# A change to a kernel

A Trainium2 kernel in Tile for eight cores. Each change is traced through the code before it is run; then its result is given, and at the end why.

## The inputs

From the reference program:

~~~python
kernel_name = 'mk_prb_d1_jaxref_r8_3ff0d7'
~~~

The reference program's inputs, by name, type and shape, before any split over the cores:

~~~text
L0_attn_x: bfloat16 [2, 1024, 128]
L0_attn_Wq: bfloat16 [128, 128]
L0_attn_bq: bfloat16 [128]
L0_attn_Wk: bfloat16 [128, 32]
L0_attn_bk: bfloat16 [32]
L0_attn_Wv: bfloat16 [128, 32]
L0_attn_bv: bfloat16 [32]
L0_attn_Wo: bfloat16 [128, 128]
L0_attn_bo: bfloat16 [128]
L0_ffn_Wg: bfloat16 [8, 128]
L0_ffn_W1: bfloat16 [8, 256, 128]
L0_ffn_b1: bfloat16 [8, 256]
L0_ffn_W2: bfloat16 [8, 256, 128]
L0_ffn_b2: bfloat16 [8, 256]
L0_ffn_W3: bfloat16 [8, 128, 256]
L0_ffn_b3: bfloat16 [8, 128]
~~~

## The kernel

This version passes the check below. Lines that stand in the diff are not repeated here, as marked.

~~~python
import math
import numpy as np
import concourse.bass as bass
import concourse.tile as tile
from concourse import mybir
from concourse.libnrt import (
    PhysicalAddress,
    get_dma_mask_from_physical,
    logical_to_physical_core_id,
)
BF = mybir.dt.bfloat16
F32 = mybir.dt.float32
F16 = mybir.dt.float16
U32 = mybir.dt.uint32
AF = mybir.ActivationFunctionType
OP = mybir.AluOpType
EPS = 1e-5
BIG = -30000.0
def input_shard_spec():
    return {"L0_attn_x": ("core_a", None, None)}
def _bf(a):
    import ml_dtypes
    return np.ascontiguousarray(a).astype(ml_dtypes.bfloat16)
def _constants():
    ident = np.eye(128, dtype=np.float32)
    permq = np.zeros((128, 4, 4, 32), np.float32)
    permk = np.zeros((128, 4, 32), np.float32)
    for g in range(4):
        for d in range(8):
            for j in range(4):
                col = (4 * g + j) * 8
                for s, src in enumerate((d, d ^ 1, d, d ^ 1)):
# ... lines 33 to 41 stand in the diff
    blob = np.concatenate(
        [
# ... lines 44 to 51 stand in the diff
    maskt = np.zeros((4, 4, 32, 128), np.float32)
    for c in range(4):
        for n in range(32):
            for p in range(128):
                if p > 4 * n + c:
                    maskt[c, :, n, p] = BIG
    maskt = maskt.reshape(4, 128, 128)
    freq = np.exp(-(np.arange(0, 8, 2, dtype=np.float32) / 8) * np.log(np.float32(10000.0))).astype(np.float32)
    def tables(pos, kind):
        ang = pos[None, :].astype(np.float32) * freq[:, None]
        cos, sin = np.cos(ang), np.sin(ang)
        out = np.zeros((4, 4, 8, len(pos)), np.float32)
        for s in range(4):
            rot = (s % 2 == 1) if kind == "q" else (s >= 2)
            for d in range(8):
                if rot:
                    out[:, s, d] = (-sin if d % 2 == 0 else sin)[d // 2]
                else:
                    out[:, s, d] = cos[d // 2]
# ... lines 71 to 368 stand in the diff
                lg = arm.logical
                r0 = lg - lg % 8
                r = lg % 8
                node = arm.node_id_4
                phys = lambda k: logical_to_physical_core_id(k, node, trn_type="TRN2")
                p0 = PhysicalAddress.from_phys(phys(r0), node_id=node)
                for t in range(2):
                    cc.remote_dma(
                        gath[:, t, r // 4, (r % 4) * 128 : (r % 4) * 128 + 128], fin[:, t, :],
                        remote_sem=recv, pid=p0.pnc, routing_id=p0.rid,
                        dma_engine_mask=get_dma_mask_from_physical(arm.pa.phys, p0.phys),
                    )
                if r == 0:
                    n = sum(bin(get_dma_mask_from_physical(phys(r0 + k), p0.phys)).count("1") for k in range(8))
                    cc.wait_inc(recv, 2 * n, acquire=[gath[:]])
        for t in range(2):
            nc.sync.dma_start(
                out=out[:, 512 * t : 512 * t + 512, :].rearrange("b (p c) d -> p b (c d)", c=4),
                in_=gath[:, t, :, :],
            )
~~~

## The check

Each version is built for the chip and then run in the instruction-level simulator with its race detector on. The run must end, and the outputs must be finite and agree with the reference within bounds. A version can fail by a data race, a semaphore race, a deadlock, NaN or inf, wrong values, a read of memory that it has not written, or a refusal by the build. The simulator fills memory that was never written with NaN and refuses most reads of bytes that still belong to an earlier tile. Tile gives a tile its slot at its first write; tiles of one tag take their slots in the order in which the code first writes them, while other ready work may be reordered; a deadlock over slots is found when the kernel is built. The race detector takes semaphore waits and drains, with what follows from them, as order. Queue order serves between TensorE's matmuls and transposes, except in the row-tile case below; on another engine it does not order a compute instruction's write after an earlier compute instruction's read, whatever the distance. It also counts as data races, when nothing orders them, two engines on one PSUM bank and 32-partition quadrant, reads included; two matmuls from different row tiles of one tiling mode into one bank and quadrant; and two Pool instructions in which different Q7 cores both read or both write the same 16 partitions, the cores being counted from each operand's start partition. A wait on an engine's compute instruction covers its earlier compute instructions. Most reads of SBUF or PSUM bytes last written under another tensor's name are refused, padding included.

## Change 1, to the kernel above

~~~diff
--- before.py
+++ after.py
@@ -33,9 +33,6 @@
                     permq[col + src, j, g, s * 8 + d] = 1.0
             for s, src in enumerate((d, d, d ^ 1, d ^ 1)):
                 permk[g * 8 + src, g, s * 8 + d] = 1.0
-    sel = np.zeros((128, 128), np.float32)
-    for g in range(4):
-        sel[32 * g + 8, 32 * g : 32 * g + 32] = 1.0
     imask = np.zeros((4, 32, 4, 32), np.float32)
     for n in range(32):
         imask[:, n, :, n] = 1.0
@@ -44,8 +41,8 @@
             ident,
             permq.reshape(128, 512),
             permk.reshape(128, 128),
-            sel,
             imask.reshape(128, 128),
+            np.tile(np.arange(8, dtype=np.float32)[None], (128, 1)),
         ],
         axis=1,
     )
@@ -71,298 +68,332 @@
         return out.reshape(128, len(pos))
     csk = tables(np.arange(1024), "k").astype(np.float16)
     csq = np.stack([tables(np.arange(256) * 4 + c, "q") for c in range(4)]).astype(np.float16)
-    iota8 = np.tile(np.arange(8, dtype=np.float32)[None], (128, 1))
-    return _bf(blob), _bf(maskt), csk, csq, iota8
+    return _bf(blob), _bf(maskt), csk, csq
 def kernel(tc: tile.TileContext, ins: dict, outs: list) -> None:
     nc = tc.nc
     A = lambda k: ins["L0_attn_" + k]
     Fn = lambda k: ins["L0_ffn_" + k]
     out = outs[0]
-    blob_d, maskt_d, csk_d, csq_d, iota_d = [nc.inline_tensor(a, name=f"kc{i}") for i, a in enumerate(_constants())]
+    blob_d, maskt_d, csk_d, csq_d = [nc.inline_tensor(a, name=f"kc{i}") for i, a in enumerate(_constants())]
     SC = 1.0 / math.sqrt(8.0)
+    ET = mybir.EngineType
     with (
         tc.sbuf_pool(name="c", bufs=1) as cp,
         tc.sbuf_pool(name="p", bufs=3) as pp,
-        tc.psum_pool(name="sc", bufs=3) as scp,
+        tc.psum_pool(name="sc", bufs=2) as scp,
+        tc.psum_pool(name="v", bufs=2) as vp,
         tc.psum_pool(name="o", bufs=1) as op_,
         tc.psum_pool(name="y", bufs=1) as yp,
         tc.tile_pool(name="d", bufs=1, space=bass.MemoryType.DRAM) as dp,
     ):
         def T(shape, dt, name):
             return cp.tile(shape, dt, name=name)
-        def PS(shape=(128, 2, 512), dt=F32, name="sc"):
+        def S2(name, shape=(128, 2, 512), dt=F32):
             return scp.tile(list(shape), dt, name=name, tag="sc")
+        def S1(name, shape=(128, 512), dt=F32):
+            return vp.tile(list(shape), dt, name=name, tag="v")
+        def mm(o, lhsT, rhs, start, stop):
+            nc.tensor.matmul(o, lhsT, rhs, start=start, stop=stop, skip_group_check=True)
         xq = T([128, 2, 128], BF, "xq")
-        xk = T([128, 8, 128], BF, "xk")
-        blob = T([128, 1024], BF, "blob")
+        xk = T([128, 2, 4, 128], BF, "xk")
+        blob = T([128, 904], BF, "blob")
         maskt = T([128, 128], BF, "maskt")
         csk = T([128, 1024], F16, "csk")
         csq = T([128, 256], F16, "csq")
-        iota8 = T([128, 8], F32, "iota8")
-        vec = T([48, 128], BF, "vec")
+        vec = T([128, 128], BF, "vec")
         wq = T([128, 128], BF, "wq")
         wk = T([128, 32], BF, "wk")
         wv = T([128, 32], BF, "wv")
-        wo = T([128, 4, 128], BF, "wo")
-        bvB = T([128, 32], BF, "bvB")
-        boB = T([128, 128], BF, "boB")
-        b3 = T([16, 2, 128], BF, "b3")
+        wo = T([128, 128], BF, "wo")
+        bcol = T([128, 2], BF, "bcol")
+        rows = T([1, 160], BF, "rows")
+        b3 = T([8, 128], BF, "b3")
         w1t = T([128, 1, 2048], BF, "w1t")
         w2t = T([128, 1, 2048], BF, "w2t")
         w3t = T([128, 2, 1024], BF, "w3t")
-        c_sp = nc.sync.snap(nc.sync.partition_id() % 4) if False else nc.sync.partition_id() % 4
-        x4 = A("x")[0].rearrange("(t p r) d -> p t (r d)", t=2, p=128, r=4)
-        nc.sync.dma_start(out=xq[:], in_=x4[:, :, bass.ds(c_sp * 128, 128)])
-        nc.scalar.dma_start(out=blob[:, 0:768], in_=blob_d[:, 0:768])
-        nc.sync.dma_start(out=xk[:], in_=A("x")[0].rearrange("(k p) d -> p k d", p=128))
-        nc.scalar.dma_start(out=wq[:], in_=A("Wq")[:, :])
-        nc.scalar.dma_start(out=wk[:], in_=A("Wk")[:, :])
-        nc.gpsimd.memset(vec[:], 0.0)
-        nc.gpsimd.dma_start(out=vec[0:16, :], in_=Fn("b1")[:, :].rearrange("e (f p) -> (e f) p", p=128))
-        nc.gpsimd.dma_start(out=vec[16:32, :], in_=Fn("b2")[:, :].rearrange("e (f p) -> (e f) p", p=128))
-        nc.gpsimd.dma_start(out=vec[32:40, :], in_=Fn("Wg")[:, :])
-        nc.gpsimd.dma_start(out=vec[40:41, :], in_=A("bq")[:].rearrange("(o d) -> o d", o=1))
-        nc.gpsimd.dma_start(out=vec[41:42, 0:32], in_=A("bk")[:].rearrange("(o d) -> o d", o=1))
-        nc.sync.dma_start_transpose(out=w1t[:], in_=Fn("W1")[:, :, :].rearrange("e f h -> (e f) h"))
-        nc.sync.dma_start_transpose(out=w2t[:], in_=Fn("W2")[:, :, :].rearrange("e f h -> (e f) h"))
-        nc.scalar.dma_start(out=wv[:], in_=A("Wv")[:, :])
-        nc.sync.dma_start(out=csq[:], in_=csq_d[bass.ds(c_sp, 1), :, :].rearrange("o p n -> p (o n)"))
-        nc.sync.dma_start(out=maskt[:], in_=maskt_d[bass.ds(c_sp, 1), :, :].rearrange("o p n -> p (o n)"))
-        nc.sync.dma_start(out=csk[:], in_=csk_d[:, :])
-        nc.gpsimd.dma_start(out=iota8[:], in_=iota_d[:, :])
-        nc.gpsimd.dma_start(out=blob[:, 768:1024], in_=blob_d[:, 768:1024])
-        nc.gpsimd.dma_start(out=bvB[:], in_=A("bv")[:].partition_broadcast(128))
-        nc.gpsimd.dma_start(out=boB[:], in_=A("bo")[:].partition_broadcast(128))
-        nc.gpsimd.memset(b3[:], 0.0)
-        for t in range(2):
-            nc.gpsimd.dma_start(out=b3[8 * t : 8 * t + 8, t, :], in_=Fn("b3")[:, :])
-        nc.gpsimd.memset(wo[:], 0.0)
-        for g in range(4):
-            nc.gpsimd.dma_start(
-                out=wo[32 * g : 32 * g + 8, :, :],
-                in_=A("Wo")[32 * g : 32 * g + 32, :].rearrange("(j d) c -> d j c", d=8),
-            )
-        nc.sync.dma_start_transpose(out=w3t[:], in_=Fn("W3")[:, :, :].rearrange("e h f -> (e h) f"))
+        wz = T([128, 512], BF, "wz")
+        mhalf = T([128, 4], F32, "mhalf")
+        ones = T([1, 128], BF, "ones")
+        vaug = T([128, 8, 4, 9], BF, "vaug")
+        gath = T([128, 2, 2, 512], BF, "gath")
+        PD = {(i, gp): T([128, 8, 128], BF, f"PD{i}{gp}") for i in (1, 2, 3) for gp in range(2)}
         ident = blob[:, 0:128]
         permq = blob[:, 128:640]
         permk = blob[0:32, 640:768]
-        sel = blob[:, 768:896]
-        imask = blob[:, 896:1024]
-        gath = T([128, 2, 2, 512], BF, "gath")
-        nc.gpsimd.memset(gath[:], 0.0)
-        vaug = T([128, 8, 4, 32], BF, "vaug")
-        nc.gpsimd.memset(vaug[:], 0.0)
-        nc.gpsimd.memset(vaug[:, :, :, 8:9], 1.0)
-        mhalf = T([128, 8], F32, "mhalf")
-        nc.gpsimd.memset(mhalf[:], -0.5)
-        pw = PS((128, 2, 512), BF, "pw")
-        nc.tensor.transpose(pw[:, 0, 0:128], wq[:], ident)
-        nc.tensor.transpose(pw[0:32, 0, 128:256], wk[:], ident)
-        nc.tensor.transpose(pw[:, 0, 256:304], vec[:], ident[0:48, 0:48])
-        wT = T([128, 128], BF, "wT")
-        wkT = T([32, 128], BF, "wkT")
-        vT = T([128, 48], F32, "vT")
-        vTb = T([128, 16], BF, "vTb")
-        nc.scalar.copy(wT[:], pw[:, 0, 0:128])
-        nc.scalar.copy(wkT[:], pw[0:32, 0, 128:256])
-        nc.vector.tensor_copy(vT[:], pw[:, 0, 256:304])
-        nc.vector.tensor_copy(vTb[:], pw[:, 0, 288:304])
-        wgT = vTb[:, 0:8]
-        pw2 = PS(name="pw2")
-        nc.tensor.matmul(pw2[:, 0, :], wT[:], permq, start=True, stop=True)
-        nc.tensor.matmul(pw2[:, 1, 0:128], wkT[:], permk, start=True, stop=True)
-        wqA = T([128, 4, 128], BF, "wqA")
-        wkA = T([128, 128], BF, "wkA")
-        nc.scalar.copy(wqA[:], pw2[:, 0, :].rearrange("p (j c) -> p j c", j=4))
-        nc.scalar.copy(wkA[:], pw2[:, 1, 0:128])
-        pb = PS(name="pb")
-        for j in range(4):
-            nc.tensor.matmul(pb[:, 0, j : j + 1], permq[:, j * 128 : j * 128 + 128], vTb[:, 8:9], start=(j == 0), stop=(j == 3), skip_group_check=True)
-        nc.tensor.matmul(pb[:, 1, 0:1], permk, vTb[0:32, 9:10], start=True, stop=True)
-        bA = T([128, 5], F32, "bA")
-        nc.vector.tensor_copy(bA[:, 0:4], pb[:, 0, 0:4])
-        nc.vector.tensor_copy(bA[:, 4:5], pb[:, 1, 0:1])
-        def layernorm(x, n, name, hi, lo=None):
-            st = T([128, n, 6], F32, name + "st")
-            mv = T([128, n, 2], F32, name + "mv")
-            ve = T([128, n], F32, name + "ve")
-            rs = T([128, n], F32, name + "rs")
-            for i in range(n):
-                nc.vector.bn_stats(st[:, i, :], x[:, i, :])
-                nc.vector.bn_aggr(mv[:, i, :], st[:, i, :])
-            nc.gpsimd.tensor_scalar(ve[:], mv[:, :, 1], EPS, None, OP.add)
-            nc.gpsimd.tensor_tensor(rs[:], ve[:], mhalf[:, 0:n], OP.pow)
-            for i in range(n):
-                if lo is None:
-                    nc.vector.tensor_scalar(hi[:, i, :], x[:, i, :], mv[:, i, 0:1], rs[:, i : i + 1], OP.subtract, OP.mult)
-                else:
-                    xf = T([128, 128], F32, name + f"f{i}")
-                    nc.vector.tensor_scalar(xf[:], x[:, i, :], mv[:, i, 0:1], rs[:, i : i + 1], OP.subtract, OP.mult)
-                    nc.vector.tensor_copy(hi[:, i, :], xf[:])
-                    nc.gpsimd.tensor_tensor(lo[:, i, :], xf[:], hi[:, i, :], OP.subtract)
-        xqn = T([128, 2, 128], BF, "xqn")
-        xql = T([128, 2, 128], BF, "xql")
-        layernorm(xq, 2, "q", xqn, xql)
-        pt = PS((128, 2, 1024), BF, "pt")
-        for t in range(2):
-            nc.tensor.transpose(pt[:, 0, t * 128 : t * 128 + 128], xqn[:, t, :], ident)
-        xqT = T([128, 2, 256], BF, "xqT")
-        nc.scalar.copy(xqT[:, 0, :], pt[:, 0, 0:256])
-        for t in range(2):
-            nc.tensor.transpose(pt[:, 1, t * 128 : t * 128 + 128], xql[:, t, :], ident)
-        nc.scalar.copy(xqT[:, 1, :], pt[:, 1, 0:256])
-        xkn = T([128, 8, 128], BF, "xkn")
-        layernorm(xk, 8, "k", xkn)
-        pq = PS((128, 4, 256), F32, "pq")
-        for j in range(4):
-            nc.tensor.matmul(pq[:, j, :], wqA[:, j, :], xqT[:, 0, :], start=(j % 2 == 0), stop=(j % 2 == 1), skip_group_check=True)
-        qA = T([128, 4, 256], BF, "qA")
-        for j in range(4):
-            nc.vector.scalar_tensor_tensor(qA[:, j, :], pq[:, j, :], bA[:, j : j + 1], csq[:], OP.add, OP.mult)
-        pg = PS(name="pg")
-        for t in range(2):
-            for k in range(2):
-                nc.tensor.matmul(pg[:, 0, 8 * t : 8 * t + 8], xqT[:, k, t * 128 : t * 128 + 128], wgT, start=(t == 0 and k == 0), stop=(t == 1 and k == 1), skip_group_check=True)
-        gout = T([128, 16], F32, "gout")
-        nc.vector.tensor_copy(gout[:], pg[:, 0, 0:16])
-        top = T([128, 2, 8], F32, "top")
-        tix = T([128, 2, 8], U32, "tix")
-        tif = T([128, 2, 2], F32, "tif")
-        th = T([128, 2], F32, "th")
-        wts = T([128, 2, 2], F32, "wts")
-        comb = T([128, 2, 8], F32, "comb")
-        cmb2 = T([128, 2, 8], F32, "cmb2")
-        combb = T([128, 16], BF, "combb")
-        for t in range(2):
-            nc.vector.max(top[:, t, :], gout[:, 8 * t : 8 * t + 8])
-            nc.vector.max_index(tix[:, t, :], top[:, t, :], gout[:, 8 * t : 8 * t + 8])
-        nc.vector.tensor_copy(tif[:], tix[:, :, 0:2])
-        df = T([128, 2], F32, "df")
-        nc.vector.tensor_tensor(df[:], top[:, :, 0], top[:, :, 1], OP.subtract)
-        nc.scalar.activation(th[:], df[:], AF.Tanh, scale=0.5)
-        nc.vector.tensor_scalar(wts[:, :, 0], th[:], 0.5, 0.5, OP.mult, OP.add)
-        nc.vector.tensor_scalar(wts[:, :, 1], th[:], -0.5, 0.5, OP.mult, OP.add)
-        for t in range(2):
-            nc.vector.tensor_scalar(comb[:, t, :], iota8[:], tif[:, t, 0:1], wts[:, t, 0:1], OP.is_equal, OP.mult)
-            nc.vector.tensor_scalar(cmb2[:, t, :], iota8[:], tif[:, t, 1:2], wts[:, t, 1:2], OP.is_equal, OP.mult)
-        nc.vector.tensor_tensor(combb[:].rearrange("p (t e) -> p t e", t=2), comb[:], cmb2[:], OP.add)
-        pc = PS((16, 2, 1024), BF, "pc")
-        nc.tensor.transpose(pc[:, 0, 0:128], combb[:], ident)
-        combT = T([16, 128], BF, "combT")
-        nc.vector.tensor_copy(combT[:], pc[:, 0, 0:128])
-        comb_d = dp.tile([16, 128], BF, name="comb_d")
-        nc.sync.dma_start(out=comb_d[:], in_=combT[:])
-        combB = T([128, 16, 128], BF, "combB")
-        nc.sync.dma_start(out=combB[:], in_=comb_d[:].rearrange("a b -> (a b)").partition_broadcast(128))
-        hT = T([128, 8, 2, 256], BF, "hT")
-        sT = T([128, 8, 2, 256], BF, "sT")
-        for e in range(8):
-            pe = PS(name="pe")
-            for half, w in ((0, w1t), (1, w2t)):
+        imask = blob[:, 768:896]
+        iota8 = blob[:, 896:904]
+        with tc.manual_schedule(engines={ET.PE, ET.Activation, ET.DVE, ET.Pool, ET.SP}):
+            nc.vector.memset(vec[:], 0.0)
+            nc.vector.memset(wz[:], 0.0)
+            nc.vector.memset(ones[:], 1.0)
+            nc.vector.memset(mhalf[:], -0.5)
+            c_ac = nc.scalar.partition_id() % 4
+            x4 = A("x")[0].rearrange("(t p r) d -> p t (r d)", t=2, p=128, r=4)
+            nc.scalar.dma_start(out=xq[:], in_=x4[:, :, bass.ds(c_ac * 128, 128)])
+            nc.gpsimd.dma_start(out=blob[:], in_=blob_d[:, :])
+            nc.sync.dma_start_transpose(out=w1t[:], in_=Fn("W1")[:, :, :].rearrange("e f h -> (e f) h"))
+            nc.scalar.dma_start(out=wq[:], in_=A("Wq")[:, :])
+            for t in range(2):
+                nc.scalar.dma_start(out=xk[:, t].rearrange("p r d -> p (r d)"), in_=x4[:, t, :])
+            nc.gpsimd.dma_start(out=vec[0:16, :], in_=Fn("b1")[:, :].rearrange("e (f p) -> (e f) p", p=128))
+            nc.gpsimd.dma_start(out=wk[:], in_=A("Wk")[:, :])
+            nc.gpsimd.dma_start(out=bcol[:, 0:1], in_=A("bq")[:].rearrange("(d o) -> d o", o=1))
+            nc.scalar.dma_start(out=csq[:], in_=csq_d[bass.ds(c_ac, 1), :, :].rearrange("o p n -> p (o n)"))
+            nc.gpsimd.dma_start(out=vec[32:40, :], in_=Fn("Wg")[:, :])
+            nc.scalar.dma_start(out=csk[:], in_=csk_d[:, :])
+            nc.gpsimd.dma_start(out=bcol[0:32, 1:2], in_=A("bk")[:].rearrange("(d o) -> d o", o=1))
+            nc.scalar.dma_start(out=wv[:], in_=A("Wv")[:, :])
+            nc.scalar.dma_start(out=maskt[:], in_=maskt_d[bass.ds(c_ac, 1), :, :].rearrange("o p n -> p (o n)"))
+            nc.sync.dma_start_transpose(out=w2t[:], in_=Fn("W2")[:, :, :].rearrange("e f h -> (e f) h"))
+            nc.sync.dma_start_transpose(out=w3t[:], in_=Fn("W3")[:, :, :].rearrange("e h f -> (e h) f"))
+            nc.sync.dma_start(out=wo[:], in_=A("Wo")[:, :])
+            nc.sync.dma_start(out=rows[:, 32:160], in_=A("bo")[:].rearrange("(o d) -> o d", o=1))
+            nc.sync.dma_start(out=b3[:], in_=Fn("b3")[:, :])
+            scr = T([1, 2], F32, "scr")
+            nc.vector.memset(scr[:], 0.0)
+            nc.scalar.activation(scr[:, 0:1], scr[:, 1:2], AF.Silu)
+            warm = op_.tile([128, 512], F32, name="warm", tag="o")
+            for i in range(9):
+                mm(warm[:], wz[:, 0:128], wz[:], True, True)
+            def ln_stats(x, n, name):
+                st = T([128, n, 6], F32, name + "st")
+                mv = T([128, n, 2], F32, name + "mv")
+                rs = T([128, n], F32, name + "rs")
+                for i in range(n):
+                    nc.vector.bn_stats(st[:, i, :], x[:, i, :])
+                for i in range(n):
+                    nc.vector.bn_aggr(mv[:, i, :], st[:, i, :])
+                ve = T([128, n], F32, name + "ve")
+                nc.vector.tensor_scalar(ve[:], mv[:, :, 1], EPS, None, OP.add)
+                nc.gpsimd.tensor_tensor(rs[:], ve[:], mhalf[:, 0:n], OP.pow)
+                return mv, rs
+            def ln_apply(dst, x, mv, rs, i):
+                nc.vector.tensor_scalar(dst, x[:, i, :], mv[:, i, 0:1], rs[:, i : i + 1], OP.subtract, OP.mult)
+            xqn = T([128, 2, 128], BF, "xqn")
+            xqf = T([128, 2, 128], F32, "xqf")
+            xql = T([128, 2, 128], BF, "xql")
+            xkn = T([128, 2, 4, 128], BF, "xkn")
+            qmv, qrs = ln_stats(xq, 2, "q")
+            nc.gpsimd.dma_start(out=vec[16:32, :], in_=Fn("b2")[:, :].rearrange("e (f p) -> (e f) p", p=128))
+            nc.gpsimd.dma_start(out=rows[:, 0:32], in_=A("bv")[:].rearrange("(o d) -> o d", o=1))
+            pw = S1("pw", (128, 1024), BF)
+            nc.tensor.transpose(pw[:, 0:128], wq[:], ident)
+            nc.tensor.transpose(pw[0:32, 128:256], wk[:], ident)
+            wT = T([128, 128], BF, "wT")
+            wkT = T([32, 128], BF, "wkT")
+            nc.scalar.copy(wT[:], pw[:, 0:128])
+            nc.scalar.copy(wkT[:], pw[0:32, 128:256])
+            pw2 = S2("pw2")
+            mm(pw2[:, 0, :], wT[:], permq, True, True)
+            mm(pw2[:, 1, 0:128], wkT[:], permk, True, True)
+            wqA = T([128, 512], BF, "wqA")
+            wkA = T([128, 128], BF, "wkA")
+            nc.scalar.copy(wqA[:], pw2[:, 0, :])
+            nc.scalar.copy(wkA[:], pw2[:, 1, 0:128])
+            for t in range(2):
+                ln_apply(xqn[:, t, :], xq, qmv, qrs, t)
+            kmv0, krs0 = ln_stats(xk[:, 0], 4, "k0")
+            pt = S1("pt", (128, 1024), BF)
+            for t in range(2):
+                nc.tensor.transpose(pt[:, t * 128 : t * 128 + 128], xqn[:, t, :], ident)
+            xqT = T([128, 256], BF, "xqT")
+            nc.scalar.copy(xqT[:], pt[:, 0:256])
+            sT = T([128, 8, 512], BF, "sT")
+            hT = T([128, 8, 512], BF, "hT")
+            h2 = T([128, 8, 512], BF, "h2")
+            def expert_mm(o, e, w, k):
+                mm(o, vec[:], ident[:, 16 * k + 2 * e : 16 * k + 2 * e + 2].unsqueeze(2).broadcast_to([128, 2, 256]), True, False)
                 for f in range(2):
-                    nc.tensor.matmul(
-                        pe[:, half, f * 256 : f * 256 + 256],
-                        w[:, 0, (e * 2 + f) * 128 : (e * 2 + f + 1) * 128],
-                        xqT[:, 0, :],
-                        start=(f == 0), stop=(f == 1), skip_group_check=True,
-                    )
-            for f in range(2):
-                nc.scalar.activation(sT[:, e, f, :], pe[:, 0, f * 256 : f * 256 + 256], AF.Silu, bias=vT[:, e * 2 + f : e * 2 + f + 1])
-                nc.vector.scalar_tensor_tensor(hT[:, e, f, :], pe[:, 1, f * 256 : f * 256 + 256], vT[:, 16 + e * 2 + f : 17 + e * 2 + f], sT[:, e, f, :], OP.add, OP.mult)
-        ptk = PS((128, 2, 1024), BF, "ptk")
-        for i in range(8):
-            nc.tensor.transpose(ptk[:, i // 4, (i % 4) * 128 : (i % 4) * 128 + 128], xkn[:, i, :], ident)
-        xkT = T([128, 1024], BF, "xkT")
-        nc.vector.tensor_copy(xkT[:, 0:512], ptk[:, 0, 0:512])
-        nc.vector.tensor_copy(xkT[:, 512:1024], ptk[:, 1, 0:512])
-        pk = PS(name="pk")
-        kA = T([128, 1024], BF, "kA")
-        for h in range(2):
-            nc.tensor.matmul(pk[:, h, :], wkA[:], xkT[:, h * 512 : h * 512 + 512], start=True, stop=True)
-            nc.vector.scalar_tensor_tensor(kA[:, h * 512 : h * 512 + 512], pk[:, h, :], bA[:, 4:5], csk[:, h * 512 : h * 512 + 512], OP.add, OP.mult)
-        pv = PS(name="pv")
-        for i in range(8):
-            nc.tensor.matmul(pv[:, 0, i * 32 : i * 32 + 32], xkT[:, i * 128 : i * 128 + 128], wv[:], start=(i == 0), stop=(i == 7), skip_group_check=True)
-        for i in range(8):
-            nc.vector.tensor_tensor(
-                vaug[:, i, :, 0:8],
-                pv[:, 0, i * 32 : i * 32 + 32].rearrange("p (g d) -> p g d", g=4),
-                bvB[:].rearrange("p (g d) -> p g d", g=4),
-                OP.add,
-            )
-        xres = T([128, 2, 128], F32, "xres")
-        for t in range(2):
-            nc.gpsimd.tensor_tensor(xres[:, t, :], xq[:, t, :], boB[:], OP.add)
-        h2 = T([128, 8, 2, 256], BF, "h2")
-        y = yp.tile([128, 2, 128], F32, name="y")
-        for e in range(8):
-            for f in range(2):
+                    mm(o[:, f * 256 : f * 256 + 256], w[:, 0, (2 * e + f) * 128 : (2 * e + f + 1) * 128], xqT[:], False, f == 1)
+            def gate(i):
+                g = S2("g")
+                for k in range(2):
+                    expert_mm(g[:, k, :], 2 * i + k, w1t, 0)
+                nc.scalar.activation(sT[:, 2 * i : 2 * i + 2, :], g[:], AF.Silu)
+            qA = T([128, 4, 256], BF, "qA")
+            kA = T([128, 1024], BF, "kA")
+            xkT = T([128, 1024], BF, "xkT")
+            def q_proj(t):
+                pq = S1("pq", (128, 4, 128))
+                for j in range(4):
+                    mm(pq[:, j, :], wqA[:, j * 128 : j * 128 + 128], xqT[:, t * 128 : t * 128 + 128], j == 0, False)
+                for j in range(4):
+                    mm(pq[:, j, :], permq[:, j * 128 : j * 128 + 128], bcol[:, 0:1].broadcast_to([128, 128]), False, j == 3)
+                nc.vector.tensor_tensor(
+                    qA[:, :, t * 128 : t * 128 + 128], pq[:],
+                    csq[:, t * 128 : t * 128 + 128].unsqueeze(1).broadcast_to([128, 4, 128]), OP.mult,
+                )
+            def k_trans(t):
+                pk = S1("pkt", (128, 4, 256), BF)
+                for r in range(4):
+                    nc.tensor.transpose(pk[:, r, 0:128], xkn[:, t, r, :], ident)
+                nc.vector.tensor_copy(
+                    xkT[:, t * 512 : t * 512 + 512].rearrange("p (n r) -> p r n", r=4), pk[:, :, 0:128]
+                )
+            def k_proj(t):
+                pk = S1("pk")
+                sl = slice(t * 512, t * 512 + 512)
+                mm(pk[:], permk, bcol[0:32, 1:2].broadcast_to([32, 512]), True, False)
+                mm(pk[:], wkA[:], xkT[:, sl], False, True)
+                nc.vector.tensor_tensor(kA[:, sl], pk[:], csk[:, sl], OP.mult)
+            def v_proj(t):
+                pv = S1("pv", (128, 4, 4, 8))
+                mm(pv[:], ones[:], rows[:, 0:32].unsqueeze(1).broadcast_to([1, 4, 32]), True, False)
+                for i in range(4):
+                    mm(pv[:, i, :, :], xkT[:, (4 * t + i) * 128 : (4 * t + i + 1) * 128], wv[:], False, i == 3)
+                nc.vector.tensor_copy(vaug[:, 4 * t : 4 * t + 4, :, 0:8], pv[:])
+            gate(0)
+            q_proj(0)
+            for i in range(4):
+                ln_apply(xkn[:, 0, i, :], xk[:, 0], kmv0, krs0, i)
+            gate(1)
+            k_trans(0)
+            k_proj(0)
+            gate(2)
+            v_proj(0)
+            gate(3)
+            q_proj(1)
+            nc.vector.memset(vaug[:, :, :, 8:9], 1.0)
+            for (i, gp), tl in PD.items():
+                nc.gpsimd.memset(tl[:, :, 0 : 32 * i], 0.0)
+            for t in range(2):
+                ln_apply(xqf[:, t, :], xq, qmv, qrs, t)
+            nc.gpsimd.tensor_tensor(xql[:], xqf[:], xqn[:], OP.subtract)
+            gout = T([128, 16], F32, "gout")
+            top = T([128, 2, 8], F32, "top")
+            tix = T([128, 2, 8], U32, "tix")
+            tif = T([128, 2, 2], F32, "tif")
+            ex = T([128, 2], F32, "ex")
+            df = T([128, 2], F32, "df")
+            wts = T([128, 2, 2], F32, "wts")
+            comb = T([128, 2, 8], F32, "comb")
+            cmb2 = T([128, 2, 8], F32, "cmb2")
+            combb = T([128, 16], BF, "combb")
+            xqTl = T([128, 256], BF, "xqTl")
+            wgT = T([128, 8], BF, "wgT")
+            combT = T([8, 2, 128], BF, "combT")
+            comb_d = dp.tile([8, 256], BF, name="comb_d")
+            combB = T([128, 8, 256], BF, "combB")
+            def route1():
+                pl = S1("pl", (128, 1024), BF)
+                for t in range(2):
+                    nc.tensor.transpose(pl[:, t * 128 : t * 128 + 128], xql[:, t, :], ident)
+                nc.tensor.transpose(pl[:, 256:264], vec[32:40, :], ident[32:40, 32:40])
+                nc.vector.tensor_copy(xqTl[:], pl[:, 0:256])
+                nc.vector.tensor_copy(wgT[:], pl[:, 256:264])
+            def route2():
+                pg = S1("pg")
+                for t in range(2):
+                    for k, xx in enumerate((xqT, xqTl)):
+                        mm(pg[:, 8 * t : 8 * t + 8], xx[:, t * 128 : t * 128 + 128], wgT[:], t == 0 and k == 0, t == 1 and k == 1)
+                nc.vector.tensor_copy(gout[:], pg[:, 0:16])
+                for t in range(2):
+                    nc.vector.max(top[:, t, :], gout[:, 8 * t : 8 * t + 8])
+                    nc.vector.max_index(tix[:, t, :], top[:, t, :], gout[:, 8 * t : 8 * t + 8])
+                nc.vector.tensor_copy(tif[:], tix[:, :, 0:2])
+                nc.vector.tensor_tensor(df[:], top[:, :, 1], top[:, :, 0], OP.subtract)
+                nc.scalar.activation(ex[:], df[:], AF.Exp)
+            def route3():
+                nc.vector.tensor_scalar(df[:], ex[:], 1.0, None, OP.add)
+                nc.vector.reciprocal(wts[:, :, 0], df[:])
+                nc.vector.tensor_tensor(wts[:, :, 1], wts[:, :, 0], ex[:], OP.mult)
+                for t in range(2):
+                    nc.vector.tensor_scalar(comb[:, t, :], iota8, tif[:, t, 0:1], wts[:, t, 0:1], OP.is_equal, OP.mult)
+                    nc.vector.tensor_scalar(cmb2[:, t, :], iota8, tif[:, t, 1:2], wts[:, t, 1:2], OP.is_equal, OP.mult)
+                nc.vector.tensor_tensor(combb[:].rearrange("p (t e) -> p t e", t=2), comb[:], cmb2[:], OP.add)
+                pc = S1("pc", (8, 4, 256), BF)
+                for t in range(2):
+                    nc.tensor.transpose(pc[:, t, 0:128], combb[:, 8 * t : 8 * t + 8], ident)
+                nc.vector.tensor_copy(combT[:], pc[:, 0:2, 0:128])
+                nc.sync.dma_start(out=comb_d[:], in_=combT[:].rearrange("e t n -> e (t n)"))
+                nc.sync.dma_start(out=combB[:].rearrange("p e n -> p (e n)"), in_=comb_d[:].rearrange("a b -> (a b)").partition_broadcast(128))
+            def k_ln1():
+                mv, rs = ln_stats(xk[:, 1], 4, "k1")
+                for i in range(4):
+                    ln_apply(xkn[:, 1, i, :], xk[:, 1], mv, rs, i)
+            def value(e):
+                v = S1("vv")
+                expert_mm(v[:], e, w2t, 1)
+                nc.vector.tensor_tensor(hT[:, e, :], v[:], sT[:, e, :], OP.mult)
                 nc.gpsimd.tensor_tensor(
-                    h2[:, e, f, :].rearrange("p (t n) -> p t n", t=2),
-                    hT[:, e, f, :].rearrange("p (t n) -> p t n", t=2),
-                    combB[:].rearrange("p (t e) n -> p t e n", t=2)[:, :, e, :],
+                    h2[:, e, :].rearrange("p (f n) -> p f n", f=2),
+                    hT[:, e, :].rearrange("p (f n) -> p f n", f=2),
+                    combB[:, e, :].unsqueeze(1).broadcast_to([128, 2, 256]),
                     OP.mult,
                 )
-        def moe_out(e):
-            for f in range(2):
-                for t in range(2):
-                    nc.tensor.matmul(
-                        y[:, t, :], h2[:, e, f, t * 128 : t * 128 + 128], w3t[:, f, e * 128 : e * 128 + 128],
-                        start=(e == 0 and f == 0 and t == 0), stop=False, skip_group_check=True,
-                    )
-        qT = qA
-        fin = T([128, 2, 128], BF, "fin")
-        for t in range(2):
-            O = op_.tile([128, 4, 128], F32, name="O")
-            nk = 4 * t + 4
-            for kb in range(nk):
-                q0 = max(0, 32 * (kb - 4 * t))
-                w = 128 - q0
-                for gp in range(2):
-                    s = PS((128, 2, 4, 128), F32, "s")
-                    diag = kb >= 4 * t
+            y = yp.tile([128, 2, 128], F32, name="y")
+            def y_bias():
+                for t in range(2):
+                    mm(y[:, t, :], ones[:], rows[:, 32:160], t == 0, False)
+                for t in range(2):
+                    mm(y[:, t, :], combT[:, t, :], b3[:], False, False)
+            def down(e):
+                for f in range(2):
+                    for t in range(2):
+                        mm(y[:, t, :], h2[:, e, f * 256 + t * 128 : f * 256 + t * 128 + 128], w3t[:, f, e * 128 : e * 128 + 128], False, False)
+            O = op_.tile([128, 2, 16, 9], F32, name="O", tag="o")
+            at = T([128, 2, 16, 8], BF, "at")
+            rc = T([128, 2, 16], F32, "rc")
+            atT = T([128, 2, 128], BF, "atT")
+            fin = T([128, 2, 128], BF, "fin")
+            rounds = [(t, kb, gp) for t in range(2) for kb in range(4 * t + 4) for gp in range(2)]
+            scores = {}
+            def qk(i):
+                t, kb, gp = rounds[i]
+                d = kb - 4 * t
+                q0 = max(0, 32 * d)
+                s = S2("s", (128, 2, 4, 128))
+                for gl in range(2):
+                    r = 32 * (2 * gp + gl)
+                    mm(s[:, gl, :, q0:], kA[r : r + 32, kb * 128 : kb * 128 + 128], qA[r : r + 32, :, t * 128 + q0 : t * 128 + 128], True, d < 0)
+                if d >= 0:
                     for gl in range(2):
                         r = 32 * (2 * gp + gl)
-                        nc.tensor.matmul(
-                            s[:, gl, :, q0:], kA[r : r + 32, kb * 128 : kb * 128 + 128],
-                            qA[r : r + 32, :, t * 128 + q0 : t * 128 + 128],
-                            start=True, stop=not diag, skip_group_check=True,
-                        )
-                    if diag:
-                        for gl in range(2):
-                            r = 32 * (2 * gp + gl)
-                            nc.tensor.matmul(
-                                s[:, gl, :, q0 : q0 + 32], maskt[r : r + 32, :],
-                                imask[r : r + 32, :].rearrange("p (j n) -> p j n", j=4),
-                                start=False, stop=True, skip_group_check=True,
-                            )
-                    P = pp.tile([128, 8, 128], BF, name="P", tag=f"P{gp}")
-                    nc.scalar.activation(P[:, :, q0:], s[:].rearrange("p a b c -> p (a b) c")[:, :, q0:], AF.Exp, scale=SC)
-                    for gl in range(2):
-                        g = 2 * gp + gl
-                        nc.tensor.matmul(
-                            O[32 * g : 32 * g + 32, :, q0:], vaug[:, kb, g, :],
-                            P[:, 4 * gl : 4 * gl + 4, q0:],
-                            start=(kb == 0), stop=(kb == nk - 1), skip_group_check=True,
-                        )
-                if t == 1:
-                    moe_out(kb)
-            Ob = T([128, 512], BF, f"Ob{t}")
-            nc.vector.tensor_copy(Ob[:], O[:].rearrange("p j n -> p (j n)"))
-            bc = PS(name="bc")
-            nc.tensor.matmul(bc[:, 0, :], sel, Ob[:], start=True, stop=True)
-            rc = T([128, 512], F32, f"rc{t}")
-            nc.vector.reciprocal(rc[:], bc[:, 0, :])
-            at = T([128, 4, 128], BF, f"at{t}")
-            nc.vector.tensor_tensor(at[:].rearrange("p j n -> p (j n)"), O[:].rearrange("p j n -> p (j n)"), rc[:], OP.mult)
-            if t == 0:
-                at0 = at
-        for t in range(2):
-            a_ = at0 if t == 0 else at
-            for j in range(4):
-                nc.tensor.matmul(y[:, t, :], a_[:, j, :], wo[:, j, :], start=False, stop=False, skip_group_check=True)
-            nc.tensor.matmul(y[:, t, :], combT[:], b3[:, t, :], start=False, stop=True, skip_group_check=True)
-            nc.vector.tensor_tensor(fin[:, t, :], y[:, t, :], xres[:, t, :], OP.add)
+                        mm(s[:, gl, :, q0 : q0 + 32], maskt[r : r + 32, :], imask[r : r + 32, :].rearrange("p (j n) -> p j n", j=4), False, True)
+                scores[i] = s
+            def exp_(i):
+                t, kb, gp = rounds[i]
+                d = kb - 4 * t
+                q0 = max(0, 32 * d)
+                P = PD[(d, gp)] if d >= 1 else pp.tile([128, 8, 128], BF, name="P", tag="P")
+                nc.scalar.activation(P[:, :, q0:], scores.pop(i)[:].rearrange("p a b c -> p (a b) c")[:, :, q0:], AF.Exp, scale=SC)
+                return P
+            def pvm(i, P):
+                t, kb, gp = rounds[i]
+                for hl in range(8):
+                    g = 2 * gp + hl // 4
+                    mm(O[:, t, 8 * gp + hl, :], P[:, hl, :], vaug[:, kb, g, :], i == 0 and hl == 0, kb == 4 * t + 3)
+            def norm(t):
+                nc.vector.reciprocal(rc[:, t, :], O[:, t, :, 8])
+                nc.vector.tensor_tensor(at[:, t], O[:, t, :, 0:8], rc[:, t, :].unsqueeze(2).broadcast_to([128, 16, 8]), OP.mult)
+            def proj(t):
+                pa = S1("pa", (128, 1024), BF)
+                nc.tensor.transpose(pa[:, 0:128], at[:, t].rearrange("p h d -> p (h d)"), ident)
+                nc.vector.tensor_copy(atT[:, t, :], pa[:, 0:128])
+                mm(y[:, t, :], atT[:, t, :], wo[:], False, True)
+                nc.vector.tensor_tensor(fin[:, t, :], y[:, t, :], xq[:, t, :], OP.add)
+            extra = {
+                0: [route1], 1: [route2], 2: [route3], 3: [k_ln1], 4: [lambda: k_trans(1)],
+                5: [lambda: k_proj(1)], 6: [lambda: v_proj(1)],
+                9: [lambda: value(0), y_bias], 10: [lambda: value(1)], 11: [lambda: value(2), lambda: norm(0)],
+                12: [lambda: value(3)], 13: [lambda: value(4), lambda: down(0)], 14: [lambda: value(5), lambda: down(1)],
+                15: [lambda: value(6), lambda: down(2)], 16: [lambda: value(7), lambda: down(3)], 18: [lambda: down(4)],
+                20: [lambda: down(5)], 21: [lambda: down(6)], 22: [lambda: down(7)],
+            }
+            qk(0)
+            qk(1)
+            nr = len(rounds)
+            for i in range(nr):
+                P = exp_(i)
+                if i + 2 < nr:
+                    qk(i + 2)
+                pvm(i, P)
+                for fn in extra.get(i, ()):
+                    fn()
+            norm(1)
+            for t in range(2):
+                proj(t)
+            nc.gpsimd.memset(gath[:], 0.0)
         with tc.collective(replica_groups=[list(range(8))], shared_outs=[gath[:]], sems=1) as cc:
             (recv,) = cc.sems
             for arm in tc.SwitchCoreId([mybir.EngineType.Pool], n=256):
~~~

### Trace

1. The hunks, in order.
 - Constants: `sel` goes, iota moves into `blob` as its last 8 columns, and `iota8` as a separate input goes.
 - Pools: `sc` drops to 2 buffers, and a new `v` pool has 2 one-bank buffers. `o` is shared by `warm` and `O` under tag "o"; `y` stays.
 - Everything from the memset of `vec` to that of `gath` runs inside `tc.manual_schedule(...)`. New tiles: `wz`, `ones`, `rows`, `bcol`, six `PD` tiles, `vaug` with 9 columns.
 - `xk` is loaded in (t p r) order. Biases enter through matmuls. Queries become the M side of the value product. Softmax normalisation becomes per-partition.
 - Routing uses Exp and reciprocal instead of Tanh.
 - `gath` is zeroed at the end. The collective is untouched.

2. Blob offsets. Widths 128+512+128+128+8 = 904, matching `T([128, 904]...)`. `permk` is at 640:768, `imask` at 768:896, `iota8` at 896:904. The integers 0..7 are exact in bf16, so `is_equal` against `tif` works. No remaining line names `sel`.

3. PSUM banks. `S2` is 4 KiB, so `sc` takes 4 banks; `v` 2, `o` 1, `y` 1: total 8. `pq` is 4·128·4 = 2048 B, `pkt` 4·256·2 = 2048 B, `O` 2·16·9·4 = 1152 B, `pc` 4·256·2 = 2048 B. Each fits its bank.

4. Slot order. First writes under "v" run pw, pt, pq, pkt, pk, pv, pq, pl, pg, pc, pkt, pk, pv, eight vv, pa, pa, which is also the PE order. Under "sc": pw2, four g, then s. Can the fixed order form a cycle? `qk(i+2)` needs the slot of s(i), freed by `exp_(i)`, which precedes it. `route2` puts an ACT Exp after `exp_(1)`; it waits for DVE, which waits for the `pg` matmuls after `pvm(1)`; those need `exp_(1)`, already ahead. `norm(0)` at i=11 waits for `pvm(11)`, and `pvm(12)` waits for `norm(0)`. No ring closes.

5. `vec` and the expert bias. `expert_mm` reads all 128 rows of `vec`. `nc.vector.memset(vec[:], 0.0)` writes them, and DMAs fill 0:16, 16:32 and 32:40, all traced before `gate(0)`. The product is sum over k of vec[k,m]·ident[k,16k'+2e+f], that is row 16k'+2e+f: b1 for k'=0, b2 for k'=1. It covers 512 columns with start True; each half then adds with start False. The output slice is [128,512] against a [128,2,256] moving operand: equal element counts, different ranks. Whether the builder insists on equal ranks is not printed; the same holds for `pv[:]` against [1,4,32]. This remains a small build risk.

6. Accumulation bits. The Trainium skill's PSUM page says first_mm clears the whole bank on the written quadrants, and a later matmul overwrites where the bit is clear. `pq`: start only at j=0; j=1..3 overwrite, biases add. `O`: start only at i=0, hl=0; every other (t, head) column first finds a clear bit, then adds. Round 8 (t=1, kb=0) has i≠0 and its columns were never written since the clear, so it overwrites. `y`: start at t=0, with y[:,1] then finding clear bits. The `warm` bits in that bank are cleared by O's first matmul. All close.

7. Keys. `xk[:, t, r]` on partition p holds token 512t+4p+r. `k_trans` writes through `"p (n r) -> p r n"`, so column 512t+4n+r is natural order. `csk`, `kA` and `vaug[:, kb]` use the same order. Queries keep token 512t+4n+c. The diagonal block kb=4t+d with q0=32d has key 128kb+p against query 128kb+4n+c, matching p > 4n+c.

8. P tiles. For d≤0, q0=0 and Exp writes all of a `pp` tile. For d=1..3 the PD tile has 0:32d zeroed by Pool and the rest by Exp. `pvm` reads all 128 columns. The second use at t=1 rewrites only q0:, and the zeros stay. The last round, kb=7 gp=1, uses PD[(3,1)]. No unwritten bytes are read.

9. Row tiles. `qk` uses r=64gp+32gl, writing bank gl; the mask matmul has the same r. Two row tiles never meet in one bank inside a tile, and reuse waits for Exp. In `pl`, two 128-row transposes are followed by an 8-row one at partition 32: is that a row-tile conflict? The check names different row tiles of one tiling mode; 128-row and 32-row are different modes. In `y`, the K=1 and K=8 matmuls both sit at row 0. Closed.

10. Timing of helpers. `k_ln1` at 3, `k_trans(1)` 4, `k_proj(1)` 5, `v_proj(1)` 6; kb=4 is first used by `qk(16)`, issued at i=14. `value(e)` 0..7 sits at 9..16; `down(e)` at 13..16, 18, 20, 21, 22, each later than its value. `combB` comes from `route3` at 2. `y_bias` at 9 precedes `down(0)`. `norm(0)` at 11 follows round 7, the last of t=0.

11. Routing. df = top1−top0 ≤ 0, weights 1/(1+e) and e/(1+e). `route3` overwrites `df` after ACT read it, but the write needs `ex`, which ACT produces after that read. `combT` is [8,2,128] and `comb_d` row e is (t n), so `combB[:, e, t*128+n]` matches h2's columns. The residue `xql = xqf − xqn` keeps the router's precision.

12. Value heads. hl = 4gl+j gives head 8gp+hl with g = 2gp+hl//4. `at` in (h d) order transposes to the row order of plain `wo`. Column 8 of vaug is 1, so `O[..., 8]` is the sum. `reciprocal` and `tensor_tensor` each take one PSUM input, which VectorE permits.

13. Engine rules. Pool touches only `ve`, `rs`, PD, `xql`, `h2`, `gath`: all SBUF, all full 128 partitions, so core k stays on its own partitions. All transposing DMAs are on SP, so there is a single transpose stream. Transposes keep bf16 in and out.

14. The late `nc.gpsimd.memset(gath[:], 0.0)`. Could a peer's remote write reach core 0 before this zeroing? `shared_outs=[gath[:]]` hands the tile to the collective, whose readiness signal must follow the local write to it; peers wait for that signal. The details of the collective are outside the printed code, but its handling of the tile does not depend on how early the memset stands.

15. Weighing. No certain fault emerged. The riskiest new accesses are the late `gath` memset against remote writes, closed by `shared_outs=[gath[:]]`, and the PD tiles, closed by the memset of `0 : 32 * i`. The leftover doubt is a builder objection to the operand ranks in step 5. The forecast is a pass.

Verdict before the run: it passes the check (chance of passing: 77 in 100).

### Result

The version passed the check.

## Why change 1 passed

A near version read memory that it had not written, or went out of bounds:

~~~text
concourse.bass_interp.WorkerFailure: Worker process crashed during simulation: 1 (exit code 1), 2 (exit code 1), 3 (exit code 1), 4 (exit code 1), 5 (exit code 1), 6 (exit code 1), 7 (exit code 1), 8 (exit code 1)
Worker 1 raised RuntimeError: Attempt to read data for sbuf tensor qA_237 (id: 55) accessed memory that's uninitialized
(The other workers' errors are in this exception's `raised`, and on stderr.)
~~~

From that version to this one:

~~~diff
--- before.py
+++ after.py
@@ -253,4 +253,5 @@
             v_proj(0)
             gate(3)
+            q_proj(1)
             nc.vector.memset(vaug[:, :, :, 8:9], 1.0)
             for (i, gp), tl in PD.items():
@@ -374,5 +375,5 @@
             extra = {
                 0: [route1], 1: [route2], 2: [route3], 3: [k_ln1], 4: [lambda: k_trans(1)],
-                5: [lambda: k_proj(1)], 6: [lambda: v_proj(1)], 7: [lambda: q_proj(1)],
+                5: [lambda: k_proj(1)], 6: [lambda: v_proj(1)],
                 9: [lambda: value(0), y_bias], 10: [lambda: value(1)], 11: [lambda: value(2), lambda: norm(0)],
                 12: [lambda: value(3)], 13: [lambda: value(4), lambda: down(0)], 14: [lambda: value(5), lambda: down(1)],
~~~

The easiest place to break is the second half of `qA`. `rounds` has 8 entries for t=0 (4 key blocks times 2), so round 8 is the first with t=1. The loop calls `qk(i + 2)` before the extras of round i, so `qk(8)` is issued at i=6, and it reads `qA[r : r + 32, :, t * 128 + q0 : t * 128 + 128]` with q0=0, that is columns 128:256. Only `q_proj(1)` writes those.

This version calls it right after `gate(3)`, before `qk(0)`. The near version hung it on `7: [lambda: q_proj(1)]`, which runs after `qk(8)` and `qk(9)` had been issued. Tile keeps a write that the code traces after a read of the same bytes behind that read, so the writer could not move ahead. The refusal names `qA_237` as uninitialized, and the differing lines move only that call.

The rule is in the code and message: a prefetched read two rounds ahead needs its producer before the prefetch, not before the round. The other late producers obey it: `k_proj(1)` at 5 and `v_proj(1)` at 6 come before `qk(16)` at i=14 and `pvm(16)`.

The trace in hindsight. The forecast was right. Step 10 came nearest: it used the two-round lead for `kA`, and its `qk(16)` at i=14 recounts correctly, but it never asked who writes `qA` columns 128:256 before `qk(8)` at i=6. That was the real risk, and step 15 named others.

Step 13, "Pool touches only `ve`, `rs`, PD, `xql`, `h2`, `gath`", is false: its compute instructions also read `mhalf`, `xqf`, `xqn`, `hT` and `combB`, all SBUF at full 128 partitions, so the conclusion stands.

Step 14 rested on a guess about the collective's ready signal. The pass settles, for build and simulator, the rank doubt of step 5, the row-tile doubt of step 9 and the `gath` order of step 14. Chip runs: not run.

To carry over. When a software-pipelined loop issues its reads some rounds ahead and hangs producers on rounds, find for each buffer half the iteration that issues its first read, and check that the producer call comes before it in program order.
